# A change to a kernel

A Trainium2 kernel in Tile for eight cores. Each change is traced through the code before it is run; then its result is given, and at the end why.

## The inputs

From the reference program:

~~~python
kernel_name = 'mk_recurrent_d1_jaxref_r4_c27aff'
~~~

The reference program's inputs, by name, type and shape, before any split over the cores:

~~~text
L0_attn_hidden_states: bfloat16 [2, 2048, 1024]
L0_attn_w_qkv: bfloat16 [1536, 1024]
L0_attn_b_qkv: bfloat16 [1536]
L0_attn_w_dense: bfloat16 [1024, 1024]
L0_attn_b_dense: bfloat16 [1024]
L0_ffn_W: bfloat16 [1024, 1024]
L0_ffn_b: bfloat16 [1024]
L0_ffn_A: bfloat16 [1024, 32]
L0_ffn_Bmat: bfloat16 [32, 1024]
L0_ffn_LiMEs: bfloat16 [8, 32]
~~~

## The kernel

This version passes the check below. Parts that the changes do not touch are left out, as marked.

~~~python
import numpy as np
import ml_dtypes
import concourse.tile as tile
import concourse.bass as bass
from concourse import mybir
A = mybir.AluOpType
F = mybir.ActivationFunctionType
BF = mybir.dt.bfloat16
F32 = mybir.dt.float32
PSUM = bass.MemoryType.PSUM
X = mybir.AxisListType.X
GROUPS = [list(range(8))]
S = 2048
CH = 256
def input_shard_spec():
    return {
        "L0_attn_w_qkv": (("core_b", "hbm"), None),
        "L0_attn_b_qkv": (("core_b", "hbm"),),
    }
def _consts():
    d = np.arange(0, 32, 2, dtype=np.float32) / 32
    inv = 1.0 / (np.float32(1000000.0) ** d)
    fr = np.outer(np.arange(S, dtype=np.float32), inv)
    emb = np.concatenate([fr, fr], -1).T
    cos = np.tile(np.cos(emb), (4, 1))
    sin = np.tile(np.sin(emb), (4, 1))
    eye = np.eye(128, dtype=np.float32)
    rot32 = np.zeros((32, 32), np.float32)
    for m in range(32):
        if m < 16:
            rot32[m + 16, m] = -1.0
        else:
            rot32[m - 16, m] = 1.0
    rot = np.kron(np.eye(4, dtype=np.float32), rot32)
    reps = []
    for g in range(2):
        r = np.zeros((128, 128), np.float32)
        p = np.zeros((128, 128), np.float32)
        r[32 * g : 32 * g + 32] = np.tile(np.eye(32, dtype=np.float32), (1, 4))
        p[32 * g : 32 * g + 32] = np.tile(rot32, (1, 4))
        reps += [r, p]
    mats = np.concatenate([eye, rot] + reps, 1)
    bf = ml_dtypes.bfloat16
    return mats.astype(bf), np.stack([cos, sin], 1).astype(bf)
def _segments(c):
    segs = []
    q0 = 2 * c
    segs.append((q0, 0, 128, 0, True))
    segs.append((q0, 128, 128, 0, False))
    segs.append((q0 + 1, 128, 128, 0, True))
    lo = max(0, 2 * c - 6)
    for j in range(lo, 2 * c):
        segs.append((j, 0, 256, 0, False))
    if c >= 4:
        j = 2 * c - 7
        segs.append((j, 0, 128, 0, False))
        segs.append((j, 128, 128 if c in (5, 7) else 64, 64, False))
        segs.append((j - 1, 0, 64, 64, False))
        if c >= 6:
            segs.append((3, 0, 256, 64, False))
    return segs
def _slots(c):
    slots, cur, used = [], [], 0
    for kt, q, n, p0, tri in _segments(c):
        while n:
            take = min(n, 512 - used)
            cur.append((kt, q, take, p0, tri, used))
            used += take
            q += take
            n -= take
            if used == 512:
                slots.append((cur, used))
                cur, used = [], 0
    if cur:
# ... lines 75 to 77 left out
BIAS_SAFE = 0.5
MIN_FILL = 1.2
PE_SLOW = 1.24
class _Clock:
    def __init__(self):
        self.pe = self.act = self.dve = self.dma = 0.0
        self.slow = PE_SLOW
    def mm(self, cost, ready=0.0):
        self.pe = max(self.pe, ready) + cost * self.slow
        return self.pe
    def on(self, eng, cost, ready):
        t = max(getattr(self, eng), ready + 0.1) + cost
        setattr(self, eng, t)
        return t
    def load(self, kb, transpose=False):
        self.dma += kb / 284.0 + 0.12 if transpose else kb / 322.0
        return self.dma + 1.0
class _Fill:
    def __init__(self, ck):
        self.q = []
        self.ck = ck
        self.late = []
        self.cur = None
        self.forced = False
        self.warm = None
        self.hook = lambda: None
    def add(self, gen, ready=0.0, key=0):
        e = [gen, ready, key]
        self.q.append(e)
        self.q.sort(key=lambda v: v[2])
        return e
    def step(self, e):
        try:
            e[1] = next(e[0]) or 0.0
        except StopIteration:
            self.q.remove(e)
    def keep_warm(self, until):
        if self.warm and until > self.ck.pe + 0.3:
            self.warm(min(40, int((until - self.ck.pe - 0.1) / 0.09)))
    def pull(self, until):
        while self.ck.pe + 0.25 <= until:
            e = next((e for e in self.q if e[2] == 0 and e[1] <= self.ck.pe), None)
            if e is not None:
                self.step(e)
                continue
            e = self.cur
            if e not in self.q or e[1] > self.ck.pe:
                e = self.cur = next((e for e in self.q if e[1] <= self.ck.pe), None)
            if e is None:
                t = min((e[1] for e in self.q), default=1e9)
                self.keep_warm(min(t, until))
                if t + 0.25 > until:
                    return
                self.ck.pe = t
                continue
            self.step(e)
            self.hook()
    def drain(self, e):
        self.forced = True
        while e in self.q:
            self.keep_warm(e[1])
            self.ck.pe = max(self.ck.pe, e[1])
            self.step(e)
            self.hook()
        self.forced = False
    def run_late(self, now):
        for t, f in [v for v in self.late if v[0] <= now]:
            f()
        self.late = [v for v in self.late if v[0] > now]
def kernel(tc, ins, outs):
# ... lines 148 to 158 left out
    ET = mybir.EngineType
    from contextlib import ExitStack
    with ExitStack() as st:
        P1 = st.enter_context(tc.tile_pool(name="p1", bufs=1))
        P2 = st.enter_context(tc.tile_pool(name="p2", bufs=2))
        P3 = st.enter_context(tc.tile_pool(name="p3", bufs=3))
        P4 = st.enter_context(tc.tile_pool(name="p4", bufs=4))
        PP = st.enter_context(tc.tile_pool(name="pp", bufs=3))
        PS = st.enter_context(tc.tile_pool(name="psnd", bufs=5))
        ps_s = st.enter_context(tc.tile_pool(name="ps_s", bufs=5, space=PSUM))
        ps_c = st.enter_context(tc.tile_pool(name="ps_c", bufs=1, space=PSUM))
        ps_m = st.enter_context(tc.tile_pool(name="ps_m", bufs=2, space=PSUM))
        st.enter_context(tc.manual_schedule(engines={ET.PE, ET.Activation, ET.SP, ET.DVE, ET.Pool}))
        mats = P1.tile([128, 768], BF, name="mats")
        eye, rot = mats[:, 0:128], mats[:, 128:256]
        neg = P1.tile([128, 33], BF, name="neg")
        rep = [(mats[:, 256 + 256 * g : 384 + 256 * g], mats[:, 384 + 256 * g : 512 + 256 * g]) for g in range(2)]
        wqT = P1.tile([128, 8, 384], BF, name="wqT")
        wkv = P1.tile([128, 8, 4, 32], BF, name="wkv")
        wrow = P1.tile([33, 384], BF, name="wrow")
        QT = [P1.tile([128, S], BF, name=f"QT{g}") for g in range(2)]
        KT = [P1.tile([128, S], BF, name=f"KT{g}") for g in range(2)]
        V = P1.tile([128, 16, 64], BF, name="V")
        xoT = P1.tile([128, 8, 512], BF, name="xoT")
        WT = P1.tile([128, 8, 1024], BF, name="WT")
        wdT = P1.tile([128, 8, 1024], BF, name="wdT")
        AW = P1.tile([128, 8, 40], BF, name="AW")
        LiT = P1.tile([32, 8], BF, name="LiT")
        LiS = P1.tile([8, 32], BF, name="LiS")
        Baug = P1.tile([33, 1024], BF, name="Baug")
        bdh = P1.tile([128, 512], BF, name="bdh")
        twos = P1.tile([128, 32], BF, name="twos")
        b8 = P1.tile([1, 8], BF, name="b8")
        zpT = P1.tile([33, 512], BF, name="zpT")
        zT = P1.tile([32, 512], BF, name="zT")
        u_t = P1.tile([128, 8, 512], BF, name="u_t")
        xres = P1.tile([128, 8, 512], BF, name="xres")
        xo = [u_t[:, 2 * i : 2 * i + 2, :].rearrange("p a f -> p (a f)") for i in range(4)]
        ones = P1.tile([128, 128], BF, name="ones")
        mhalf = P1.tile([128, 4], F32, name="mhalf")
        rall = P1.tile([128, 16, 8], F32, name="rall")
        mxs = P1.tile([128, 8, 3], F32, name="mxs")
        mx = P1.tile([128, 3], F32, name="mx")
        bqr = P2.tile([128, 512], BF, name="bqr", tag="ot")[0:1, 0:384]
        gr = P1.tile([128, 4], F32, name="gr")
        bnd = P1.tile([1, 1], F32, name="bnd")
        unsafe = P1.tile([1, 1], mybir.dt.int32, name="unsafe")
        UNITS = [(0, 256), (256, 256), (512, 256), (768, 256), (1024, 512), (1536, 512)]
        nu = len(UNITS)
        stb = [P1.tile([128, n // 128, 33], BF, name=f"stb{i}") for i, (r, n) in enumerate(UNITS)]
        cst = {}
        xt = {}
        ck = _Clock()
        ck.dma = 0.8
        at = {}
        fill = _Fill(ck)
        dq = []
        def dve_work(lead=0.4):
            while dq:
                eng = getattr(ck, (dq[0] + ("dve",))[2])
                if eng >= ck.pe + lead or dq[0][0] > max(eng, ck.pe) + 0.1:
                    return
                dq.pop(0)[1]()
        fill.hook = dve_work
        def load_x(u):
            r0, n = UNITS[u]
            xt[u] = []
            for r in range(r0, r0 + n, 256):
                t_ = P4.tile([128, 2, 1024], BF, name="xt", tag="xt")
                nc.sync.dma_start(t_[:], x[bass.ds(bq_i, 1), r : r + 256, :].rearrange("o (n p) d -> p (o n) d", p=128))
                xt[u] += [t_[:, 0, :], t_[:, 1, :]]
                at["x", u, (r - r0) // 256] = ck.load(512)
        xTs = {}
        def load_xT(u):
            r0, n = UNITS[u]
            xTs[u] = P3.tile([128, 8, 512], BF, name="xT", tag="xT")[:, :, 0:n]
            nc.sync.dma_start_transpose(xTs[u], x[bass.ds(bq_i, 1), r0 : r0 + n, :].rearrange("o t d -> (o t) d"))
            at["xT", u] = ck.load(2 * n, True)
        def load_cs(u, eng):
            r0, n = UNITS[u]
            cst[u] = P2.tile([128, 2, 512], BF, name="cst", tag="cst")[:, :, 0:n]
            eng.dma_start(cst[u], cs_d[:, :, r0 : r0 + n])
            at["cs", u] = ck.load(n / 2)
# ... lines 242 to 274 left out
        whi = P2.tile([33, 384], BF, name="whi", tag="rows")
        nc.gpsimd.memset(gr[:], 0.0)
        def proj_sums():
# ... lines 278 to 280 left out
            pws = ps_m.tile([128, 512], F32, name="pws", tag="m")
# ... lines 282 to 289 left out
        def score_bound():
            pg = ps_m.tile([128, 4, 32], F32, name="pgram", tag="m")
# ... lines 292 to 300 left out
            nc.vector.tensor_reduce(gr[:, 0:3], pg[:, 0:3, :], axis=X, op=A.add, apply_absolute_value=True)
            nc.vector.tensor_reduce(gr[0:1, 3:4], bqr, axis=X, op=A.max, apply_absolute_value=True)
            nc.vector.tensor_scalar(gr[0:1, 3:4], gr[0:1, 3:4], NORM2_SAFE / BIAS_SAFE, None, op0=A.mult)
            nc.vector.tensor_reduce(mx[:, 2:3], gr[:], axis=X, op=A.max)
            ck.on("dve", 0.5, ck.pe)
        def warm(n, pool=ps_c, tag="cd"):
            pw_ = pool.tile([128, 512], F32, name="warm", tag=tag)
            for _ in range(n):
                nc.tensor.matmul(pw_[:, 0:128], lhsT=ones[:], rhs=ones[:], start=True, stop=True)
        rsb = [P1.tile([128, n // 128], BF, name=f"rsb{i}") for i, (r, n) in enumerate(UNITS)]
        rstd = [P1.tile([128, n // 128], F32, name=f"rs{i}") for i, (r, n) in enumerate(UNITS)]
        def ln_stats(src, mv):
            stt = P3.tile([128, 2, 6], F32, name="stt", tag="stt")
            for k in range(2):
                nc.vector.bn_stats(stt[:, k, :], src[:, 512 * k : 512 * k + 512])
            nc.vector.bn_aggr(mv, stt[:])
        def stats(u):
            nt = UNITS[u][1] // 128
            E = nc.vector if u < 2 else nc.gpsimd
            mv = P3.tile([128, 4, 2], F32, name="mv", tag="mv")
            ve = P3.tile([128, 4], F32, name="ve", tag="ve")
            stt = {}
            on_act = {2: (0, 1), 3: (0, 1)}.get(u, ())
            def half(i, k):
                src, rdy = xt[u][i], at["x", u, i // 2]
                if i in on_act:
                    if k == 0:
                        stt[i] = P3.tile([128, 1], F32, name="nb", tag="nb"), P2.tile([128, 1024], BF, name="jk", tag="xn")
                        nc.scalar.activation(stt[i][1][:], src, F.Copy, scale=-1.0 / 32768, accum_out=stt[i][0][:])
                    else:
                        nc.scalar.activation(stt[i][1][:], src, F.Square, scale=1.0 / 32, bias=stt[i][0][:], accum_out=mv[:, i, 1:2])
                        E.tensor_scalar(mv[:, i, 0:1], stt[i][0][:], -32.0, None, op0=A.mult)
                    at["sa", u] = ck.on("act", 0.95 + 0.1 * k, rdy)
                else:
                    if k == 0:
                        stt[i] = P3.tile([128, 2, 6], F32, name="stt", tag="stt")
                    nc.vector.bn_stats(stt[i][:, k, :], src[:, 512 * k : 512 * k + 512])
                    ck.on("dve", 0.51, rdy)
                    if k == 1:
                        nc.vector.bn_aggr(mv[:, i, :], stt[i][:])
                        ck.dve += 0.3
                if i < nt - 1 or k == 0:
                    return
                s_, v = stb[u], ve[:, 0:nt]
                E.tensor_scalar(v, mv[:, 0:nt, 1], 1e-5, None, op0=A.add)
                nc.gpsimd.tensor_tensor(rstd[u][:], v, mhalf[:, 0:nt], op=A.pow)
                E.tensor_copy(s_[:, :, 0], mv[:, 0:nt, 0])
                E.tensor_copy(s_[:, :, 32], mv[:, 0:nt, 0])
                E.tensor_tensor(s_[:, :, 1], mv[:, 0:nt, 0], s_[:, :, 0], op=A.subtract)
                E.tensor_copy(rsb[u][:], rstd[u][:])
                E.tensor_tensor(s_[:, :, 2], v, rstd[u][:], op=A.mult)
                at["st", u] = max(ck.dve, at.get(("sa", u), 0.0)) + (1.5 if u < 2 else 2.3)
            for i in range(nt):
                for k in range(2):
                    dq.append((at["x", u, i // 2], lambda i=i, k=k: half(i, k), "act" if i in on_act else "dve"))
        def prep(u):
            r0, n = UNITS[u]
            nt = n // 128
            tok = slice(r0, r0 + n)
            first = u < 4
            fsm = n / 2400.0
            pst, ptag = (ps_s, "sc") if u == 0 else (ps_m, "m")
            def evac(o, i, ready, rate=1.0):
                ca, cd_ = 0.05 + n / 1200, 0.07 + rate * n / 960
                if max(ck.act, ready) + ca <= max(ck.dve, ready) + cd_:
                    nc.scalar.copy(o, i)
                    return ck.on("act", ca, ready)
                nc.vector.tensor_copy(o, i)
                return ck.on("dve", cd_, ready)
            def scaled(dst, src, ready):
                m = src.shape[0]
                if ck.act + 0.05 + n / 1200 < max(ck.dve, ready) + n / 1600:
                    raw = P2.tile([128, 512], BF, name="raw", tag="raw")[0:m, 0:n]
                    nc.scalar.copy(raw, src)
                    ready, src = ck.on("act", 0.05 + n / 1200, ready), raw
                    c1 = 0.07 + n / 1920
                else:
                    c1 = tt
                nc.vector.tensor_tensor(dst[:, 1, 0:n], src, sin[0:m, :], op=A.mult)
                nc.vector.tensor_tensor(dst[:, 0, 0:n], src, cos[0:m, :], op=A.mult)
                return ck.on("dve", 2 * c1, max(ready, tcr))
            tt = 0.07 + n / 960
            while ("st", u) not in at:
                if fill.forced:
                    dq.pop(0)[1]()
                else:
                    yield max(ck.pe + 0.5, at["x", u, nt // 2 - 1])
            cos = sin = rows = tcr = None
            def per_token():
                nonlocal cos, sin, rows, tcr
                pt = pst.tile([128, 2, 512], BF, name="pt", tag=ptag)
                for i in range(nt):
                    if i and u > 1:
                        yield
                    nc.tensor.transpose(pt[0:33, 0, 128 * i : 128 * i + 128], stb[u][:, i, :], eye)
                    nc.tensor.transpose(pt[:, 1, 128 * i : 128 * i + 128], rsb[u][:, i : i + 1].to_broadcast([128, 128]), eye)
                    t = ck.mm(0.25)
                rows = P2.tile([33, 512], BF, name="rows", tag="rows")
                rB = P2.tile([128, 512], BF, name="rB", tag="rB")
                crs = P2.tile([128, 2, 512], BF, name="crs", tag="crs")
                t = evac(rB[:, 0:n], pt[:, 1, 0:n], t, 0.5)
                evac(rows[:, 0:n], pt[0:33, 0, 0:n], t, 0.5)
                E = nc.vector if first else nc.gpsimd
                for a in range(2):
                    E.tensor_tensor(crs[:, a, 0:n], cst[u][:, a, :], rB[:, 0:n], op=A.mult)
                tcr = ck.on("dve", 0.14 + n / 960, t) if first else t + 2.4
                cos, sin = crs[:, 0, 0:n], crs[:, 1, 0:n]
            if u:
                yield at["st", u]
                yield from per_token()
            def gap():
                if u == 0 and dq and dq[0][0] < getattr(ck, dq[0][2]) + 0.3:
                    dq.pop(0)[1]()
            yield at["xT", u]
            pk = pst.tile([128, 512], F32, name="pk", tag=ptag)[:, 0:n]
            for k in range(8):
                nc.tensor.matmul(pk, lhsT=wkv[:, k, :, :].rearrange("p a c -> p (a c)"), rhs=xTs[u][:, k, :], start=(k == 0), stop=False)
                ck.mm(fsm)
                yield
            if u == 0:
                yield max(at["st", u], at["mats"])
                yield from per_token()
                gap()
            nc.tensor.matmul(pk, lhsT=wrow[:, 256:384], rhs=rows[:, 0:n], start=False, stop=True)
            t = ck.mm(fsm)
            tk = P2.tile([64, 2, 512], BF, name="tk", tag="tk")
            vT = P1.tile([128, 512], BF, name="vT", tag="vT")
            tvr = evac(vT[64:128, 0:n], pk[64:128, :], t)
            tkr = scaled(tk, pk[0:64, :], t)
            gap()
            yield
            pqs = {}
            def q_proj(g):
                pq = pst.tile([128, 512], F32, name="pq", tag=ptag)[:, 0:n]
                for k in range(8):
                    nc.tensor.matmul(pq, lhsT=wqT[:, k, 192 * g : 192 * g + 128], rhs=xTs[u][:, k, :], start=(k == 0), stop=False)
                    ck.mm(fsm)
                    yield
                nc.tensor.matmul(pq, lhsT=wrow[:, 128 * g : 128 * g + 128], rhs=rows[:, 0:n], start=False, stop=True)
                t = ck.mm(fsm)
                tq = P2.tile([128, 2, 512], BF, name="tq", tag="tq")
                pqs[g] = tq, scaled(tq, pq, t)
                if g == 0:
                    gap()
                yield
            kfree = {}
            def k_rep(g):
                pr = pst.tile([128, 512], F32, name="pr", tag=ptag)[:, 0:n]
                nc.tensor.matmul(pr, lhsT=rep[g][0][0:64, :], rhs=tk[:, 0, 0:n], start=True, stop=False)
                nc.tensor.matmul(pr, lhsT=rep[g][1][0:64, :], rhs=tk[:, 1, 0:n], start=False, stop=True)
                t = ck.mm(2 * fsm)
                at["k", u, g] = evac(KT[g][:, tok], pr, t)
            def q_rot(g):
                p2 = pst.tile([128, 512], F32, name="p2", tag=ptag)[:, 0:n]
                nc.tensor.matmul(p2, lhsT=rot, rhs=pqs[g][0][:, 1, 0:n], start=True, stop=True)
                t = ck.mm(fsm)
                nc.vector.tensor_tensor(QT[g][:, tok], p2, pqs[g][0][:, 0, 0:n], op=A.add)
                at["q", u, g] = ck.on("dve", tt, t)
            def v_tr():
                pv = pst.tile([128, 4, 64], BF, name="pv", tag=ptag)
                for i in range(nt):
                    nc.tensor.transpose(pv[:, i, :], vT[64:128, 128 * i : 128 * i + 128], eye[64:128, 64:128])
                t = ck.mm(0.05 * nt)
                nc.vector.tensor_tensor(V[:, r0 // 128 : r0 // 128 + nt, :], pv[:, 0:nt, :], rstd[u][:].unsqueeze(2).to_broadcast([128, nt, 64]), op=A.mult)
                ck.on("dve", 0.3, t)
            yield from q_proj(0)
            yield from q_proj(1)
            yield max(tkr, pqs[0][1] - 0.8)
            k_rep(0)
            yield
            k_rep(1)
            yield pqs[0][1]
            q_rot(0)
            yield max(tvr, pqs[1][1] - 0.3)
            v_tr()
            yield pqs[1][1]
            q_rot(1)
        own = {}
        def own_stats(i):
            mv = P4.tile([128, 2], F32, name="mvo", tag="mvo")
            rs = P4.tile([128, 1], F32, name="rso", tag="rso")
            ln_stats(xo[i], mv[:])
            nc.gpsimd.tensor_scalar(rs[:], mv[:, 1:2], 1e-5, None, op0=A.add)
            nc.gpsimd.tensor_tensor(rs[:], rs[:], mhalf[:, 0:1], op=A.pow)
            own[i] = mv, rs
            ck.on("dve", 1.29, at["xo"])
        def own_apply(i):
            mv, rs = own[i]
            xn = P2.tile([128, 1024], BF, name="xn", tag="xn")
            nc.vector.tensor_scalar(xn[:], xo[i], mv[:, 0:1], rs[:], op0=A.subtract, op1=A.mult)
            nc.sync.dma_start_transpose(xoT[:, :, 128 * i : 128 * i + 128], xn[:])
            t = ck.on("dve", 0.46, at["xo"])
            ck.dma = max(ck.dma, t)
            at["own"] = ck.load(256, True) + 0.5
        def load_own():
            for bb in range(2):
                for h in range(2):
                    src = x[bb, 1024 * h : 1024 * h + 1024, :].rearrange("(c s t) d -> s c t d", s=8, t=32)[bass.ds(pid, 1)]
                    nc.sync.dma_start(xo[2 * bb + h], src.rearrange("s c t d -> (s c) t d"))
                    at["xo"] = ck.load(256)
        def load_res():
            for bb in range(2):
                for o in range(2):
                    j = 32 * (2 * bb + o)
                    src = x[bb, :, 512 * o : 512 * o + 512].rearrange("(c s t) d -> s t c d", s=8, t=32)[bass.ds(pid, 1)]
                    nc.sync.dma_start(xres[j : j + 32, :, :], src.rearrange("s t c d -> (s t) c d"))
        def load_small():
            nc.sync.dma_start(AW[:, :, 0:32], Am[:, :].rearrange("(k p) r -> p k r", p=128))
            nc.sync.dma_start(LiS[:], Li[:, :])
            nc.sync.dma_start(Baug[0:32, :], Bm[:, :])
            nc.sync.dma_start(Baug[32:33, :], b[:].unsqueeze(0))
            for j in range(4):
                o = j % 2
                nc.sync.dma_start(bdh[32 * j : 32 * j + 32, :], bd[512 * o : 512 * o + 512].unsqueeze(0).to_broadcast([32, 512]))
            nc.sync.dma_start(b8[:], b[0:8].unsqueeze(0))
        def router():
            yield max(at["res"], at["own"]) + 1.0
            for i, t_ in enumerate((xTs[nu - 1][:, 0, 510:512], wdT[:, 7, 1022:1024], xTs[nu - 2][:, 0, 510:512])):
                nc.gpsimd.tensor_copy(mxs[:, i, 0:2], t_)
            nc.gpsimd.tensor_copy(AW[:, :, 32:40], WT[:, :, 0:8])
            nc.gpsimd.tensor_scalar(bdh[:], bdh[:], 0.5, None, op0=A.mult)
            eyef = P1.tile([128, 128], F32, name="eyef")
            nc.gpsimd.tensor_copy(eyef[:], eye)
            onef = P1.tile([2, 128], F32, name="onef")
            nc.gpsimd.memset(onef[:], 1.0)
            pl = ps_m.tile([32, 8], BF, name="pl", tag="m")
            nc.tensor.transpose(pl[:], LiS[:], eye[0:8, 0:8])
            nc.vector.tensor_copy(LiT[:], pl[:])
            pz = ps_m.tile([32, 512], F32, name="pz", tag="m")
            for k in range(8):
                nc.tensor.matmul(pz[:], lhsT=AW[:, k, 0:32], rhs=xoT[:, k, :], start=(k == 0), stop=(k == 7))
                ck.mm(0.22)
                yield
            nc.vector.tensor_copy(zT[:], pz[:])
            xa = xoT[:].rearrange("p k (a two) -> p k a two", two=2)
            za = zT[:].rearrange("p (a two) -> p a two", two=2)
            hs = P1.tile([128, 2, 2, 8], F32, name="hs")
            yield ck.on("dve", 0.8, ck.pe) + 0.8
            fill.drain(bound[0])
            for u in range(2):
                ph = ps_m.tile([128, 16], F32, name="ph", tag="m")
# ... lines 542 to 555 left out
            mg = P1.tile([128, 3], F32, name="mg")
            nc.vector.tensor_reduce(mg[:], mxs[:].rearrange("p r a -> p a r"), axis=X, op=A.max)
            pm = ps_m.tile([3, 128], F32, name="pm", tag="m")
            nc.tensor.transpose(pm[:], mg[:], eyef[:])
            m2 = P1.tile([3, 1], F32, name="m2")
# ... lines 561 to 564 left out
            r2 = P1.tile([2, 1], F32, name="r2")
            nc.vector.reciprocal(r2[:], m2[0:2, :])
            dg = P1.tile([2, 2], F32, name="dg")
            nc.vector.tensor_scalar(dg[:], eyef[0:2, 0:2], r2[:], 0.5, op0=A.mult, op1=A.mult)
            yield ck.on("dve", 0.8, ck.pe) + 0.8
            pb = ps_m.tile([128, 2], F32, name="pb", tag="m")
            nc.tensor.matmul(pb[:], lhsT=onef[:], rhs=dg[:], start=True, stop=True)
            sc2 = P1.tile([128, 2], F32, name="sc2")
            nc.vector.tensor_copy(sc2[:], pb[:])
            lg = P1.tile([128, 2, 8], F32, name="lg")
            nc.vector.tensor_scalar(lg[:], hs[:, :, 0, :], sc2[:, 0:1], None, op0=A.mult)
            nc.vector.scalar_tensor_tensor(lg[:], hs[:, :, 1, :], sc2[:, 1:2], lg[:], op0=A.mult, op1=A.add)
            m8 = P1.tile([128, 2, 8], F32, name="m8")
            sm = P1.tile([128, 2, 1], F32, name="sm")
# ... lines 579 to 587 left out
            mk = P1.tile([128, 2, 8], F32, name="mk")
# ... lines 589 to 597 left out
            wb = P1.tile([128, 2, 8], BF, name="wb")
            nc.vector.tensor_tensor(wb[:], mk[:], sm[:].to_broadcast([128, 2, 8]), op=A.mult)
            yield ck.on("dve", 0.8, ck.pe) + 0.8
            pw = ps_m.tile([8, 2, 128], BF, name="pw", tag="m")
            for u in range(2):
                nc.tensor.transpose(pw[:, u, :], wb[:, u, :], eye)
            wT = P2.tile([128, 512], BF, name="wT", tag="raw")[0:8, 0:256]
            nc.vector.tensor_scalar(wT, pw[:].rearrange("p u a -> p (u a)"), 0.5, None, op0=A.mult)
            yield ck.on("dve", 0.8, ck.pe) + 0.8
            pp = ps_m.tile([32, 256], F32, name="pp", tag="m")
# ... lines 608 to 614 left out
        def gate(c):
            pg = ps_m.tile([128, 512], F32, name="pg", tag="m")
# ... lines 617 to 625 left out
            def act():
                th = P2.tile([128, 512], F32, name="th", tag="th")
                nc.scalar.activation(th[:], pg[:], F.Tanh, scale=0.5)
                e = ck.on("act", 0.48, t)
                nc.vector.scalar_tensor_tensor(u_t[:, c, :], th[:], 1.0, pg[:], op0=A.add, op1=A.mult)
                ck.on("dve", 0.6, e)
            fill.late.append((t, act))
        sends, recvs, gates, done = {}, {}, {}, set()
        def exchange(c):
            snd = sends[c]
            rcv = P4.tile([128, 8, 2, 32], BF, name="rcv", tag="rcv")
            with tc.collective(replica_groups=GROUPS, shared_outs=[rcv[:]], sems=1) as cc:
                (recv,) = cc.sems
                n = cc.remote_dma_broadcast_einops(rcv[:].rearrange("p r g t -> p r (g t)"), snd[:].rearrange("p s g t -> p (s g t)"),
                                                   remote_sem=recv, rearrange="R p (S c) -> S p R c")
                cc.wait_inc(recv, n, acquire=[rcv[:]])
            recvs[c] = rcv
        def finish(c):
            while c not in gates:
                yield ck.pe + 2.0
            fill.drain(gates[c])
            fill.run_late(1e9)
            rcv = recvs[c]
            pd = ps_m.tile([128, 512], F32, name="pd", tag="m")
            for k in range(8):
                for bb, o, j, oc in TILES4:
                    nc.tensor.matmul(pd[j : j + 32, :], lhsT=rcv[:, 4 * bb + k // 2, k % 2, :], rhs=wdT[:, k, oc],
                                     start=(k == 0), stop=(k == 7), tile_position=(0, j), skip_group_check=True)
                ck.mm(0.22)
                if k < 7:
                    yield
            def post():
                tf = P2.tile([128, 512], F32, name="tf", tag="th")
                ot = P2.tile([128, 512], BF, name="ot", tag="ot")
                og = P2.tile([128, 8, 512], BF, name="og", tag="og")
                parts = 2 if c == 7 else 1
                w = 512 // parts
                for p in range(parts):
                    cs_ = slice(w * p, w * p + w)
                    E = nc.vector if c == 7 else nc.gpsimd
                    nc.vector.tensor_tensor(tf[:, cs_], pd[:, cs_], bdh[:, cs_], op=A.add)
                    E.tensor_tensor(tf[:, cs_], tf[:, cs_], u_t[:, c, cs_], op=A.mult)
                    E.tensor_tensor(ot[:, cs_], tf[:, cs_], xres[:, c, cs_], op=A.add)
                    with tc.collective(replica_groups=GROUPS, shared_outs=[og[:, :, cs_]], sems=1) as cc:
                        (recv,) = cc.sems
                        n = cc.remote_dma_broadcast_einops(og[:, :, cs_], ot[:, cs_], remote_sem=recv, repeat="R p f -> S p R f")
                        cc.wait_inc(recv, n, acquire=[og[:, :, cs_]])
                    for bb, o, j, oc in TILES4:
                        dst = out[bb, CH * c : CH * c + CH, 512 * o + w * p : 512 * o + w * p + w].rearrange("(r t) d -> t r d", t=32)
                        (nc.scalar if c == 7 and o else nc.sync).dma_start(dst, og[j : j + 32, :, cs_])
            post()
            done.add(c)
            ck.on("dve", 0.6, ck.pe)
        steps = []
        for c in range(8):
            for g in range(2):
                sl = _slots(c)
                for si, (pieces, w) in enumerate(sl):
                    steps.append((c, g, si, len(sl), pieces, w))
        N = len(steps)
        Pt, cds = {}, {}
        def qk(s):
            c, g, si, ns, pieces, w = steps[s]
            scs = [ps_s.tile([128, 512], F32, name="sc", tag="sc") for _ in range(4)]
            for kt, q, n, p0, tri, col in pieces:
                for h in range(4):
                    r = slice(32 * h, 32 * h + 32)
                    nc.tensor.matmul(scs[h][:, col : col + n], lhsT=KT[g][r, 128 * kt : 128 * kt + 128],
                                     rhs=QT[g][r, CH * c + q : CH * c + q + n], start=True, stop=True, tile_position=(32 * h, 0))
            return scs
        def ex(s, scs):
            c, g, si, ns, pieces, w = steps[s]
            P = PP.tile([128, 4, 512], BF, name="P", tag="P")
            for h in range(4):
                nc.scalar.activation(P[:, h, 0:w], scs[h][:, 0:w], F.Exp, scale=1.0 / 32)
            for kt, q, n, p0, tri, col in pieces:
                if tri:
                    nc.gpsimd.affine_select(P[:, :, col : col + n], P[:, :, col : col + n], [[0, 4], [1, n]], A.is_ge, 0.0, base=0, channel_multiplier=-1)
            Pt[s] = P
        def pv(s):
            c, g, si, ns, pieces, w = steps[s]
            if si == 0:
                cds[c, g] = ps_c.tile([128, 512], F32, name="cd", tag="cd")
            cd = cds[c, g]
            for pi, (kt, q, n, p0, tri, col) in enumerate(pieces):
                first = si == 0 and pi == 0
                last = si == ns - 1 and pi == len(pieces) - 1
                for which in range(2):
                    for h in range(4):
                        lhsT = V[p0:128, kt, 32 * g : 32 * g + 32] if which == 0 else twos[p0:128, :]
                        nc.tensor.matmul(cd[32 * h : 32 * h + 32, 256 * which + q : 256 * which + q + n], lhsT=lhsT,
                                         rhs=Pt[s][p0:128, h, col : col + n], start=(first and which == 0), stop=(last and which == 1),
                                         tile_position=(p0, 32 * h), skip_group_check=True)
            ck.mm(0.09 + w * 2 / 2400)
            if si == ns - 1:
                ck.on("dve", 1.3, ck.pe)
                if g == 0:
                    sends[c] = PS.tile([128, 8, 2, 32], BF, name="snd", tag="snd")
                dst = sends[c][:, :, g, :]
                T = P1.tile([128, 256], F32, name="T", tag="T")
                R = rall[:, 2 * c + g, :]
                RT = P1.tile([128, 256], F32, name="RT", tag="RT")
                nc.vector.transpose(T[:], cd[:, 256:512])
                nc.vector.reciprocal(R, T[:].rearrange("p (b j) -> p b j", j=32)[:, :, 0])
                nc.vector.transpose(RT[:].rearrange("p (b j) -> p b j", j=32), R.unsqueeze(2).to_broadcast([128, 8, 32]))
                nc.vector.tensor_tensor(dst, cd[:, 0:256].rearrange("p (s t) -> p s t", t=32), RT[:].rearrange("p (s t) -> p s t", t=32), op=A.mult)
        need, bound = {}, []
        ck.pe = ck.act = 4.0
        warm(75)
        stats(0)
        while dq:
            dq.pop(0)[1]()
        proj_sums()
        stats(1)
        stats(2)
        fill.warm = lambda n: warm(n, ps_c, "cd")
        fill.hook = lambda: None
        fill.drain(fill.add(prep(0)))
        fill.hook = dve_work
        fill.warm = lambda n: warm(n, ps_s, "sc")
        dve_work()
        need[1] = fill.add(prep(1), 0.0, 1)
        need[2] = fill.add(prep(2), 0.0, 2)
        def mid_loads():
            load_own()
            nc.sync.dma_start_transpose(WT[:], W[:, :])
            at["W"] = ck.load(2048, True)
            load_cs(4, nc.sync)
            load_x(nu - 1)
            load_xT(nu - 1)
            load_small()
            at["small"] = ck.load(300)
            nc.sync.dma_start_transpose(wdT[:], wd[:, :])
            at["wd"] = ck.load(2048, True)
            load_cs(nu - 1, nc.sync)
            load_res()
            at["res"] = ck.load(1024)
        def own_all():
            def last():
                own_apply(3)
                fill.add(router(), max(at["res"], at["xo"]), 0)
            for k, i in ((0, 0), (0, 1), (1, 0), (0, 2), (1, 1), (0, 3), (1, 2)):
                dq.append((max(at["xo"], 40.0), lambda k=k, i=i: (own_stats, own_apply)[k](i)))
            dq.append((max(at["xo"], 40.0), last))
# ... lines 770 to 772 left out
        for s in range(N + 1):
# ... lines 774 to 776 left out
            if s == 1:
                for u in range(3, nu - 1):
                    stats(u)
                    need[u] = fill.add(prep(u), 0.0, u)
                bound.append(fill.add(score_bound(), 0.0, nu))
                mid_loads()
                own_all()
                stats(nu - 1)
                need[nu - 1] = fill.add(prep(nu - 1), 0.0, 118)
            w = steps[s][5] if s < N else 0
            if s < N:
                ex(s, scs)
                t2 = ck.on("act", 3 * (0.05 + w / 1200), qe)
                ck.on("act", 0.05 + w / 1200, 0.0)
            fill.run_late(ck.act)
            def pv_step():
                pv(s - 1)
                c, g, si, ns, _, _ = steps[s - 1]
                if si == ns - 1 and g == 1:
                    pend.append((ck.dve, c))
            lag = s >= 1 and s + 1 < N and steps[s - 1][2] == 0
            if s >= 1 and not lag:
                pv_step()
            while pend and "wd" in at and pend[0][0] <= ck.pe + 0.5 and ck.pe > at["wd"] + 2.0 and pend[0][1] - len(done) < 4:
                t, c = pend.pop(0)
                exchange(c)
                fill.add(finish(c), max(t, ck.pe) + 4.0, 105 + 10 * c)
            dve_work()
            if s + 1 < N:
                for u in range(1, nu):
                    if UNITS[u][0] < CH * steps[s + 1][0] + CH and u in need:
                        fill.drain(need[u])
                wp = steps[s - 1][5] / 1200 * PE_SLOW + 0.1 if lag else 0.0
                fill.pull(max(t2 - 0.1 - wp, ck.pe + MIN_FILL))
                if lag:
                    pv_step()
                scs = qk(s + 1)
                qe = ck.mm(0.04 + steps[s + 1][5] / 2400, t2 + 0.1)
            dve_work()
        while fill.q or pend:
            if pend:
                t, c = pend.pop(0)
                exchange(c)
                fill.add(finish(c), t + 4.0, 105 + 10 * c)
            fill.drain(fill.q[0])
            fill.run_late(1e9)
        def redo(c):
            snd = PS.tile([128, 8, 2, 32], BF, name="snd", tag="snd")
            for g in range(2):
                for i in range(2):
                    qt = 2 * c + i
                    L = 128 * qt + 128
                    ctx = P2.tile([128, 512], BF, name="ctx", tag="ot")
                    for h in range(4):
                        r = slice(32 * h, 32 * h + 32)
                        sx = P3.tile([128, 2048], F32, name="sx", tag="xT")
                        P = PP.tile([128, 2048], BF, name="Pm", tag="P")
                        PT = P4.tile([128, 16, 128], BF, name="PT", tag="xt")
                        st_ = P2.tile([128, 4], F32, name="st_", tag="st_")
                        nc.gpsimd.memset(sx[:, 0:L], -3e38)
                        for k0 in range(0, L, 512):
                            n = min(512, L - k0)
                            ps = ps_s.tile([128, 512], F32, name="scm", tag="sc")
# ... lines 840 to 854 left out
                        cx = ps_c.tile([128, 512], F32, name="cx", tag="cd")
                        for kt in range(qt + 1):
                            ptm = ps_m.tile([128, 128], BF, name="ptm", tag="m")
# ... lines 858 to 862 left out
                    pc = ps_m.tile([128, 128], BF, name="pc", tag="m")
# ... lines 864 to 874 left out
~~~

## The check

Each version is built for the chip and then run in the instruction-level simulator with its race detector on. The run must end, and the outputs must be finite and agree with the reference within bounds. A version can fail by a data race, a semaphore race, a deadlock, NaN or inf, wrong values, a read of memory that it has not written, or a refusal by the build. The simulator fills memory that was never written with NaN and refuses most reads of bytes that still belong to an earlier tile. Tile gives a tile its slot at its first write; tiles of one tag take their slots in the order in which the code first writes them, while other ready work may be reordered; a deadlock over slots is found when the kernel is built.

## Change 1, to the kernel above

~~~diff
--- before.py
+++ after.py
@@ -43,16 +43,13 @@
     bf = ml_dtypes.bfloat16
     return mats.astype(bf), np.stack([cos, sin], 1).astype(bf)
 def _segments(c):
-    segs = []
     q0 = 2 * c
+    segs = [(j, 0, 256, 0, False) for j in range(max(0, q0 - 6), q0)]
     segs.append((q0, 0, 128, 0, True))
     segs.append((q0, 128, 128, 0, False))
     segs.append((q0 + 1, 128, 128, 0, True))
-    lo = max(0, 2 * c - 6)
-    for j in range(lo, 2 * c):
-        segs.append((j, 0, 256, 0, False))
     if c >= 4:
-        j = 2 * c - 7
+        j = q0 - 7
         segs.append((j, 0, 128, 0, False))
         segs.append((j, 128, 128 if c in (5, 7) else 64, 64, False))
         segs.append((j - 1, 0, 64, 64, False))
@@ -101,6 +98,7 @@
         self.forced = False
         self.warm = None
         self.hook = lambda: None
+        self.at = {}
     def add(self, gen, ready=0.0, key=0):
         e = [gen, ready, key]
         self.q.append(e)
@@ -132,9 +130,9 @@
                 continue
             self.step(e)
             self.hook()
-    def drain(self, e):
+    def drain(self, e, until=None):
         self.forced = True
-        while e in self.q:
+        while e in self.q and until not in self.at:
             self.keep_warm(e[1])
             self.ck.pe = max(self.ck.pe, e[1])
             self.step(e)
@@ -212,6 +210,7 @@
         ck.dma = 0.8
         at = {}
         fill = _Fill(ck)
+        fill.at = at
         dq = []
         def dve_work(lead=0.4):
             while dq:
@@ -316,7 +315,7 @@
             nc.vector.bn_aggr(mv, stt[:])
         def stats(u):
             nt = UNITS[u][1] // 128
-            E = nc.vector if u < 2 else nc.gpsimd
+            E = nc.vector
             mv = P3.tile([128, 4, 2], F32, name="mv", tag="mv")
             ve = P3.tile([128, 4], F32, name="ve", tag="ve")
             stt = {}
@@ -329,7 +328,7 @@
                         nc.scalar.activation(stt[i][1][:], src, F.Copy, scale=-1.0 / 32768, accum_out=stt[i][0][:])
                     else:
                         nc.scalar.activation(stt[i][1][:], src, F.Square, scale=1.0 / 32, bias=stt[i][0][:], accum_out=mv[:, i, 1:2])
-                        E.tensor_scalar(mv[:, i, 0:1], stt[i][0][:], -32.0, None, op0=A.mult)
+                        nc.scalar.mul(mv[:, i, 0:1], stt[i][0][:], -32.0)
                     at["sa", u] = ck.on("act", 0.95 + 0.1 * k, rdy)
                 else:
                     if k == 0:
@@ -349,7 +348,7 @@
                 E.tensor_tensor(s_[:, :, 1], mv[:, 0:nt, 0], s_[:, :, 0], op=A.subtract)
                 E.tensor_copy(rsb[u][:], rstd[u][:])
                 E.tensor_tensor(s_[:, :, 2], v, rstd[u][:], op=A.mult)
-                at["st", u] = max(ck.dve, at.get(("sa", u), 0.0)) + (1.5 if u < 2 else 2.3)
+                at["st", u] = max(ck.dve, at.get(("sa", u), 0.0)) + 1.5
             for i in range(nt):
                 for k in range(2):
                     dq.append((at["x", u, i // 2], lambda i=i, k=k: half(i, k), "act" if i in on_act else "dve"))
@@ -357,7 +356,6 @@
             r0, n = UNITS[u]
             nt = n // 128
             tok = slice(r0, r0 + n)
-            first = u < 4
             fsm = n / 2400.0
             pst, ptag = (ps_s, "sc") if u == 0 else (ps_m, "m")
             def evac(o, i, ready, rate=1.0):
@@ -400,10 +398,10 @@
                 crs = P2.tile([128, 2, 512], BF, name="crs", tag="crs")
                 t = evac(rB[:, 0:n], pt[:, 1, 0:n], t, 0.5)
                 evac(rows[:, 0:n], pt[0:33, 0, 0:n], t, 0.5)
-                E = nc.vector if first else nc.gpsimd
+                E = nc.vector
                 for a in range(2):
                     E.tensor_tensor(crs[:, a, 0:n], cst[u][:, a, :], rB[:, 0:n], op=A.mult)
-                tcr = ck.on("dve", 0.14 + n / 960, t) if first else t + 2.4
+                tcr = ck.on("dve", 0.14 + n / 960, t)
                 cos, sin = crs[:, 0, 0:n], crs[:, 1, 0:n]
             if u:
                 yield at["st", u]
@@ -411,24 +409,26 @@
             def gap():
                 if u == 0 and dq and dq[0][0] < getattr(ck, dq[0][2]) + 0.3:
                     dq.pop(0)[1]()
-            yield at["xT", u]
-            pk = pst.tile([128, 512], F32, name="pk", tag=ptag)[:, 0:n]
-            for k in range(8):
-                nc.tensor.matmul(pk, lhsT=wkv[:, k, :, :].rearrange("p a c -> p (a c)"), rhs=xTs[u][:, k, :], start=(k == 0), stop=False)
-                ck.mm(fsm)
+            tk = vT = tkr = tvr = None
+            def kv_proj():
+                nonlocal tk, vT, tkr, tvr
+                pk = pst.tile([128, 512], F32, name="pk", tag=ptag)[:, 0:n]
+                for k in range(8):
+                    nc.tensor.matmul(pk, lhsT=wkv[:, k, :, :].rearrange("p a c -> p (a c)"), rhs=xTs[u][:, k, :], start=(k == 0), stop=False)
+                    ck.mm(fsm)
+                    yield
+                if u == 0:
+                    yield max(at["st", u], at["mats"])
+                    yield from per_token()
+                    gap()
+                nc.tensor.matmul(pk, lhsT=wrow[:, 256:384], rhs=rows[:, 0:n], start=False, stop=True)
+                t = ck.mm(fsm)
+                tk = P2.tile([64, 2, 512], BF, name="tk", tag="tk")
+                vT = P1.tile([128, 512], BF, name="vT", tag="vT")
+                tvr = evac(vT[64:128, 0:n], pk[64:128, :], t)
+                tkr = scaled(tk, pk[0:64, :], t)
+                gap()
                 yield
-            if u == 0:
-                yield max(at["st", u], at["mats"])
-                yield from per_token()
-                gap()
-            nc.tensor.matmul(pk, lhsT=wrow[:, 256:384], rhs=rows[:, 0:n], start=False, stop=True)
-            t = ck.mm(fsm)
-            tk = P2.tile([64, 2, 512], BF, name="tk", tag="tk")
-            vT = P1.tile([128, 512], BF, name="vT", tag="vT")
-            tvr = evac(vT[64:128, 0:n], pk[64:128, :], t)
-            tkr = scaled(tk, pk[0:64, :], t)
-            gap()
-            yield
             pqs = {}
             def q_proj(g):
                 pq = pst.tile([128, 512], F32, name="pq", tag=ptag)[:, 0:n]
@@ -463,18 +463,34 @@
                 t = ck.mm(0.05 * nt)
                 nc.vector.tensor_tensor(V[:, r0 // 128 : r0 // 128 + nt, :], pv[:, 0:nt, :], rstd[u][:].unsqueeze(2).to_broadcast([128, nt, 64]), op=A.mult)
                 ck.on("dve", 0.3, t)
+            yield at["xT", u]
+            if u == 0:
+                yield from kv_proj()
             yield from q_proj(0)
             yield from q_proj(1)
-            yield max(tkr, pqs[0][1] - 0.8)
-            k_rep(0)
-            yield
-            k_rep(1)
-            yield pqs[0][1]
-            q_rot(0)
-            yield max(tvr, pqs[1][1] - 0.3)
-            v_tr()
-            yield pqs[1][1]
-            q_rot(1)
+            if u == 0:
+                yield max(tkr, pqs[0][1] - 0.8)
+                k_rep(0)
+                yield
+                k_rep(1)
+                yield pqs[0][1]
+                q_rot(0)
+                yield max(tvr, pqs[1][1] - 0.3)
+                v_tr()
+                yield pqs[1][1]
+                q_rot(1)
+            else:
+                yield from kv_proj()
+                yield pqs[0][1]
+                q_rot(0)
+                yield pqs[1][1]
+                q_rot(1)
+                yield tkr
+                k_rep(0)
+                yield
+                k_rep(1)
+                yield tvr
+                v_tr()
         own = {}
         def own_stats(i):
             mv = P4.tile([128, 2], F32, name="mvo", tag="mvo")
@@ -514,6 +530,8 @@
                 nc.sync.dma_start(bdh[32 * j : 32 * j + 32, :], bd[512 * o : 512 * o + 512].unsqueeze(0).to_broadcast([32, 512]))
             nc.sync.dma_start(b8[:], b[0:8].unsqueeze(0))
         def router():
+            while need[nu - 2] in fill.q:
+                yield ck.pe + 1.0
             yield max(at["res"], at["own"]) + 1.0
             for i, t_ in enumerate((xTs[nu - 1][:, 0, 510:512], wdT[:, 7, 1022:1024], xTs[nu - 2][:, 0, 510:512])):
                 nc.gpsimd.tensor_copy(mxs[:, i, 0:2], t_)
@@ -693,6 +711,10 @@
                     nc.tensor.matmul(scs[h][:, col : col + n], lhsT=KT[g][r, 128 * kt : 128 * kt + 128],
                                      rhs=QT[g][r, CH * c + q : CH * c + q + n], start=True, stop=True, tile_position=(32 * h, 0))
             return scs
+        def paired(s):
+            pieces = steps[s][4]
+            return steps[s][0] >= 4 and len(pieces) == 2 and all(p[2] == 256 and p[3] == 0 for p in pieces)
+        sums = {}
         def ex(s, scs):
             c, g, si, ns, pieces, w = steps[s]
             P = PP.tile([128, 4, 512], BF, name="P", tag="P")
@@ -702,6 +724,14 @@
                 if tri:
                     nc.gpsimd.affine_select(P[:, :, col : col + n], P[:, :, col : col + n], [[0, 4], [1, n]], A.is_ge, 0.0, base=0, channel_multiplier=-1)
             Pt[s] = P
+            if paired(s):
+                if (c, g) not in sums:
+                    sums[c, g] = P2.tile([128, 4, 256], BF, name="sm", tag="xn")
+                    nc.vector.tensor_tensor(sums[c, g][:], P[:, :, 0:256], P[:, :, 256:512], op=A.add)
+                else:
+                    for q in (0, 256):
+                        nc.vector.tensor_tensor(sums[c, g][:], sums[c, g][:], P[:, :, q : q + 256], op=A.add)
+                ck.on("dve", 0.6 if si == 0 else 1.2, ck.act)
         def pv(s):
             c, g, si, ns, pieces, w = steps[s]
             if si == 0:
@@ -709,14 +739,19 @@
             cd = cds[c, g]
             for pi, (kt, q, n, p0, tri, col) in enumerate(pieces):
                 first = si == 0 and pi == 0
-                last = si == ns - 1 and pi == len(pieces) - 1
-                for which in range(2):
+                last = si == ns - 1 and pi == len(pieces) - 1 and (c, g) not in sums
+                for which in range(1 if paired(s) else 2):
                     for h in range(4):
                         lhsT = V[p0:128, kt, 32 * g : 32 * g + 32] if which == 0 else twos[p0:128, :]
                         nc.tensor.matmul(cd[32 * h : 32 * h + 32, 256 * which + q : 256 * which + q + n], lhsT=lhsT,
                                          rhs=Pt[s][p0:128, h, col : col + n], start=(first and which == 0), stop=(last and which == 1),
                                          tile_position=(p0, 32 * h), skip_group_check=True)
-            ck.mm(0.09 + w * 2 / 2400)
+            ck.mm(0.09 + w * (1 if paired(s) else 2) / 2400)
+            if si == ns - 1 and (c, g) in sums:
+                ck.mm(0.11)
+                for h in range(4):
+                    nc.tensor.matmul(cd[32 * h : 32 * h + 32, 256:512], lhsT=twos[:], rhs=sums[c, g][:, h, :], start=False, stop=True,
+                                     tile_position=(0, 32 * h), skip_group_check=True)
             if si == ns - 1:
                 ck.on("dve", 1.3, ck.pe)
                 if g == 0:
@@ -743,7 +778,8 @@
         fill.drain(fill.add(prep(0)))
         fill.hook = dve_work
         fill.warm = lambda n: warm(n, ps_s, "sc")
-        dve_work()
+        while ("st", 1) not in at:
+            dq.pop(0)[1]()
         need[1] = fill.add(prep(1), 0.0, 1)
         need[2] = fill.add(prep(2), 0.0, 2)
         def mid_loads():
@@ -794,7 +830,7 @@
                 c, g, si, ns, _, _ = steps[s - 1]
                 if si == ns - 1 and g == 1:
                     pend.append((ck.dve, c))
-            lag = s >= 1 and s + 1 < N and steps[s - 1][2] == 0
+            lag = s >= 1 and s + 1 < N and (steps[s - 1][2] == 0 or any(p[4] for p in steps[s - 1][4]))
             if s >= 1 and not lag:
                 pv_step()
             while pend and "wd" in at and pend[0][0] <= ck.pe + 0.5 and ck.pe > at["wd"] + 2.0 and pend[0][1] - len(done) < 4:
@@ -803,9 +839,12 @@
                 fill.add(finish(c), max(t, ck.pe) + 4.0, 105 + 10 * c)
             dve_work()
             if s + 1 < N:
+                c, g, si, ns, pieces, _ = steps[s + 1]
                 for u in range(1, nu):
-                    if UNITS[u][0] < CH * steps[s + 1][0] + CH and u in need:
-                        fill.drain(need[u])
+                    r0, n = UNITS[u]
+                    if r0 < CH * c + CH and u in need:
+                        keys = any(r0 <= 128 * p[0] < r0 + n for p in pieces)
+                        fill.drain(need[u], None if keys else ("q", u, g))
                 wp = steps[s - 1][5] / 1200 * PE_SLOW + 0.1 if lag else 0.0
                 fill.pull(max(t2 - 0.1 - wp, ck.pe + MIN_FILL))
                 if lag:
~~~

### Trace

1. Hunks in order.
- `_segments`: history pieces come before the diagonal ones.
- `_Fill.drain` gains `until`, tested against `fill.at`, which is `at`.
- `stats`: the `E` operations go to the Vector engine; one scale moves to `nc.scalar.mul`; the clock estimate changes.
- `per_token`: `crs` is always written on the Vector engine.
- `prep`: `kv_proj` becomes a generator; for u>0 the order is q_proj(0), q_proj(1), kv_proj, q_rot(0), q_rot(1), k_rep(0), k_rep(1), v_tr. Tags m, tq, tk, vT.
- `router` waits until prep(4) has left the queue.
- `paired`/`sums`: a new tile `sm` [128,4,256] bf16, P2 tag xn (2 slots). `pv` skips the `twos` matmuls of paired steps and adds four final ones.
- Main loop: stats(1) is forced, `lag` is widened, the drain may be partial.

2. Slots by hand. c=0: 384 columns, one slot. c=1: kt 0,1 fill 512, then 384. c=3: three history slots, then 384. c=4: kt 2..7 in three slots, then 128·4=512 including (1,0,128), then 64+64=128. c=7: three history slots, then 512, then 128+64+256=448. Each (query, key) piece still occurs once. Only c>=4 has paired steps, si 0, 1 and 2; the (3,0,256,64) piece is excluded by `p[3] == 0`. The mask works on `col : col + n` with base 0, so a diagonal piece in a later slot is masked correctly.

3. Do the accumulate bits survive? `start=(first and which == 0)` now falls on (j,0,256). For h=0..3 it clears one bank on quadrant h, as the PSUM page of the Trainium skill describes, before any other write of that group. In c=4 columns 256:512 are untouched through si=2. At si=3 the `twos` matmuls write q 0:128 and 128:256 with bits clear, so they overwrite, and later pieces add. The closing matmul with `start=False` adds `sums` over 256:512. All 256 denominator columns are covered. For c>=4 `last` stays false because `(c, g)` is in `sums`, so there `stop` sits only on the sum matmul.

4. Contents of `sums`. si=0 adds the two halves of P; si=1 and 2 add two halves each: six key tiles, exactly those that skipped `twos`. Exp has written w=512 columns, so both halves exist. Bf16 rounding of five additions is relative 2^-9 each, then averaged over 128 rows in fp32. `P[:, :, 0:256]` and the tile have the same shape, both in SBUF, and bf16 is legal there. The final lhsT `twos[:]` is [128,32], rhs [128,256], output [32,256] at partition 32h, in the same bank. The operands suit TensorE.

5. Can tag xn deadlock? sums(c,g) lives from ex(si=0) to pv of the last step. ex of the next group's first step writes a second `sm` before that pv is traced. For c>=4 the last slot has no tri and si=4, so `lag` is false and `pv_step` follows at once; only `run_late` lies between, and its visible user is `th`. sums of the group before was released by a pv traced earlier. At the 3→4 boundary `lag` is true, but chunk 3 has no `sm`. So `dve_work` meets one live `sm` at most. An `xn` of own_apply takes the other slot until its transpose on SP has read it; SP's earlier loads wait on prep(2)/prep(3) reads, which c=3 has forced before c=4. No cycle.

6. Partial drain: are Q, K and V there before use? At c=1's first slot pieces are kt 0,1, so for u=1 `keys` is false and the drain stops once `("q",1,0)` is in `at`, set after the write of `QT[0][:, tok]`. The following slot has kt 2,3: full drain, giving K and V. The g=1 first slot asks `("q",1,1)`, already there. c=4: kt 2,3 need only Q of unit 4; the diagonal kt 8,9 forces all. c=6: unit 5 Q first, kt 12 later. c=7's si=2 holds kt 12,13, already done. `pv` of a step follows its qk, which followed the full drain, so V is written. `None not in at` keeps a plain drain unchanged.

7. Which PSUM slots are open where a partial drain stops? After q_rot(g), `p2` has its reader traced, `pk` and `pq` are evacuated. Nothing in tag m stays open, so router or finish have both slots. tq(1), tk and vT remain live. Could prep(u+1) overtake and ask for `vT` (one slot) or a third `tq` before prep(u) traces its reader? `pull` keeps `self.cur`, so overtaking is possible in principle: prep(2) may run while prep(1) is paused. At n=256 one q_proj costs about 9·0.17=1.5 in the model clock, and each pull lasts about `MIN_FILL`=1.2 or somewhat more. A third tq needs only prep(2)'s first q_proj and takes the slot freed by q_rot(0); the fourth, or `vT`, needs two or more such pulls, while the next step forces prep(1) to its end. For later units the diagonal slot arrives after at most three history slots, and prep(u) has the lower key when no cur is set. The exact clock values rest partly on left-out lines (router, gate, loads), so this stays a small risk and not a proven cycle.

8. Reordered prep for u>0. `rows`, `cos`, `sin` come from per_token, which runs before `yield at["xT", u]`. `kv_proj` assigns tk, vT, tkr, tvr through nonlocal before k_rep and v_tr read them. For u=0 kv_proj runs first and contains per_token before its `rows` use, so q_proj sees rows. tq: two tiles, both read before the next unit's. crs survives until kv_proj's `scaled`.

9. stats. The `nc.scalar.mul` writes mv[:, i, 0:1] from the accumulator tile; both are Tile tiles, so the ACT result is ordered before the Vector reads. rstd stays on GpSimd with pow; the Vector copies follow with a tracked dependency. `while ("st", 1) not in at` pops stats(1) entries first; if it has already been set the loop is skipped, so no empty pop.

10. Router guard. It yields while `need[nu-2]` is queued. A `drain` of the router before prep(4) ends would spin for ever; drains of arbitrary entries occur only in the final loop, after c=4 has forced prep(4). `need[4]` is assigned at s==1 before the entry is added. Gates' drains are left out in part, but exchange's finish only drains once `gates` is filled, after the guard.

11. Names and lag. The loop rebinding of c, g and n touches no closure seen: `pv_step` unpacks its own. A lagged pv(s-1) is still traced before qk(s+1), so P's three slots and the single cd slot keep their order; at s=N-1 and s=N lag is false.

12. Weighing up. No certain fault was met. The riskiest new access is the `sums` matmul adding into 256:512; it is closed by si=3's `twos` writes over cleared bits and `start=False`. The remaining doubt is interleaving of preps over vT and tq after partial drains, which would show as a deadlock at build. The forecast is a pass.

Verdict before the run: it passes the check (chance of passing: 75 in 100).

### Result

The version passed the check.

## Why change 1 passed

A near version deadlocked:

~~~text
concourse.bass_interp.DeadlockException: Deadlock detected!
Tile sm2_2422 (needed by I-2423, InstTensorTensor from kernel.py::733) is waiting for a slot of tag 'tq' of pool 'p2' (bufs=2); all of that tag's slots are held by tq_2176, tq_2274.
Tile pr_2477 (needed by I-2478, InstMatmult from kernel.py::449) is waiting for a slot of tag 'm' of pool 'ps_m' (bufs=2); all of that tag's slots are held by p2_2425, p2_2428.
If the tiles on a line above must be live at the same time, raise bufs= for their tag or give some of them another tag.
[cut]
~~~

From that version to this one:

~~~diff
--- before.py
+++ after.py
@@ -730,7 +730,6 @@
                     nc.vector.tensor_tensor(sums[c, g][:], P[:, :, 0:256], P[:, :, 256:512], op=A.add)
                 else:
-                    t2_ = P2.tile([128, 4, 256], BF, name="sm2", tag="tq")
-                    nc.vector.tensor_tensor(t2_[:], P[:, :, 0:256], P[:, :, 256:512], op=A.add)
-                    nc.vector.tensor_tensor(sums[c, g][:], sums[c, g][:], t2_[:], op=A.add)
+                    for q in (0, 256):
+                        nc.vector.tensor_tensor(sums[c, g][:], sums[c, g][:], P[:, :, q : q + 256], op=A.add)
                 ck.on("dve", 0.6 if si == 0 else 1.2, ck.act)
         def pv(s):
~~~

The easiest place to break was the new work in `ex`, because Tile gives a tile its slot at its first write. `ex` now puts Vector adds between the stages of a paused `prep`.

In the near version, the add for paired steps after the first wrote a fresh tile, `t2_ = P2.tile([128, 4, 256], BF, name="sm2", tag="tq")`. Its message says sm2_2422, needed by I-2423, waits while tq_2176 and tq_2274 hold both slots. Each `tq` is last read by the Vector add in `q_rot`. The tiles p2_2425 and p2_2428, numbered after sm2, fill both slots of `m`, so pr_2477 waits too. Likely those `q_rot` adds stand behind I-2423 on Vector, which closes the cycle. Likely the paused unit is the last one, since chunk 4 needs unit 4's Q first.

This version adds both halves straight into `sums[c, g][:]`, so the adds of later paired steps ask for no slot. The only new tile is `sm` in tag `xn`. Its last reader is the closing `twos` matmul in `pv`. When the next group's `sm` has been written, `pv_step` traces that matmul before `dve_work` can run `own_apply`, so `own_apply` meets one live `sm` at most. From chunk 4 on, a group's last slot holds no `tri` piece and is not its first slot, so `lag` does not delay it.

The slot rule comes from the check's text and the message.

On a chip. No chip run of this version is shown, and a pass in the simulator leaves that open.

The trace in hindsight. The forecast was right. Step 5 decided it: it followed the one new tile, `sm`, through tag `xn`, and two slots suffice because `pv_step` frees the older one before `dve_work`. Recounted: chunk 4 has slots of 512, 512, 512, 512 and 128 columns, and `sums` takes 1+2+2=5 additions. Step 7 saw that `tq` tiles stay live in a paused `prep`, but it looked for rivals only among other preps; the near version's rival came from `ex`. The pass settles its doubt over `vT` and a further `tq` for this build. Step 10 rested partly on the left-out lines of `gate`, and step 7's timing partly on left-out loads. Numerical agreement with the bf16 `sums` is settled for the test's inputs in the simulator only.

To carry over. When a change adds Vector work between the stages of a paused generator, check whether its output claims a new slot of a tag whose holders are freed only by later Vector instructions; accumulating into a tile that is already live claims none.
